# Attention window re-planned: the low-half steps of the xT and oT splits become their own steps, preparation and finishing steps move to other slots, and the next batch's key transpose gets a staging buffer

A Trainium2 kernel in raw Bass, reviewed for correctness before it was run.

## The reference

~~~python
import numpy as np
import jax
import jax.numpy as jnp
def _softmax(x, axis=-1):
    return jax.nn.softmax(x, axis=axis)
def _gelu(x):
    return jax.nn.gelu(x, approximate=True)
def _silu(x):
    return jax.nn.silu(x)
def _sigmoid(x):
    return jax.nn.sigmoid(x)
def _layernorm(x, axis=-1, eps=1e-05):
    m = jnp.mean(x, axis=axis, keepdims=True)
    v = jnp.var(x, axis=axis, keepdims=True)
    return (x - m) / jnp.sqrt(v + eps)
def _scatter_add(tgt, idx, src, axis=0):
    return tgt.at[idx].add(src)
def _segment_sum(src, seg, n):
    return jax.ops.segment_sum(src, seg, n)
kernel_name = 'mk_prb_d1_jaxref_r8_a1d580'
def setup_inputs(seed: int=0):
    np.random.seed(seed)
    _w = jnp.asarray
    def _L0_attn_setup():
        import jax, jax.numpy as jnp
        import numpy as np
        N_EMBED = 256
        N_HEAD = 16
        HEAD_DIM = N_EMBED // N_HEAD
        BATCH, SEQ = (2, 256)
        def _rotate_half(t):
            d = t.shape[-1] // 2
            x1, x2 = (t[..., :d], t[..., d:])
            return jnp.concatenate([-x2, x1], axis=-1)
        key = jax.random.key(seed)
        k1, k2, k3 = jax.random.split(key, 3)
        x = jax.random.normal(k1, (BATCH, SEQ, N_EMBED), dtype=jnp.float32)
        w_attn = jax.random.normal(k2, (N_EMBED, (N_HEAD + 2) * HEAD_DIM), dtype=jnp.float32) * N_EMBED ** (-0.5)
        w_out = jax.random.normal(k3, (N_EMBED, N_EMBED), dtype=jnp.float32) * N_EMBED ** (-0.5)
        return {'x': x, 'w_attn': w_attn, 'w_out': w_out}
    _L0_attn_in = _L0_attn_setup()
    def _L0_ffn_setup():
        import jax, jax.numpy as jnp
        import numpy as np
        TOP_K = 8
        NUM_EXPERTS = 32
        key = jax.random.key(seed)
        k1, k2, k3, k4, k5 = jax.random.split(key, 5)
        B, S, D, M, E = (4, 128, 256, 96, NUM_EXPERTS)
        return {'hidden_states': jax.random.normal(k1, (B, S, D), dtype=jnp.float32), 'gate_kernel': jax.random.normal(k2, (D, E), dtype=jnp.float32) * 0.02, 'gate_proj': jax.random.normal(k3, (E, D, M), dtype=jnp.float32) * 0.02, 'up_proj': jax.random.normal(k4, (E, D, M), dtype=jnp.float32) * 0.02, 'down_proj': jax.random.normal(k5, (E, M, D), dtype=jnp.float32) * 0.02}
    _L0_ffn_in = _L0_ffn_setup()
    _d = {'L0_attn_x': _L0_attn_in['x'], 'L0_attn_w_attn': _L0_attn_in['w_attn'], 'L0_attn_w_out': _L0_attn_in['w_out'], 'L0_ffn_gate_kernel': _L0_ffn_in['gate_kernel'], 'L0_ffn_gate_proj': _L0_ffn_in['gate_proj'], 'L0_ffn_up_proj': _L0_ffn_in['up_proj'], 'L0_ffn_down_proj': _L0_ffn_in['down_proj']}
    _x0 = _d['L0_attn_x']
    _d['L0_attn_x'] = jax.random.normal(jax.random.fold_in(jax.random.key(seed), 1), (4, 512, 256), dtype=_x0.dtype)
    del _x0
    return _d
def reference(L0_attn_x, L0_attn_w_attn, L0_attn_w_out, L0_ffn_gate_kernel, L0_ffn_gate_proj, L0_ffn_up_proj, L0_ffn_down_proj):
    def _L0_attn_ref(x, w_attn, w_out):
        import jax, jax.numpy as jnp
        import numpy as np
        N_EMBED = 256
        N_HEAD = 16
        HEAD_DIM = N_EMBED // N_HEAD
        BATCH, SEQ = (2, 256)
        def _rotate_half(t):
            d = t.shape[-1] // 2
            x1, x2 = (t[..., :d], t[..., d:])
            return jnp.concatenate([-x2, x1], axis=-1)
        B, T, E = x.shape
        H, hd = (N_HEAD, HEAD_DIM)
        qkv = x @ w_attn
        q = qkv[..., :H * hd].reshape(B, T, H, hd).transpose(0, 2, 1, 3)
        k = qkv[..., H * hd:(H + 1) * hd].reshape(B, T, 1, hd).transpose(0, 2, 1, 3)
        v = qkv[..., (H + 1) * hd:].reshape(B, T, 1, hd).transpose(0, 2, 1, 3)
        pos = 10000.0 ** ((-2.0 * jnp.arange(0, hd, 2, dtype=jnp.float32) - 1.0) / hd)
        angles = jnp.arange(T, dtype=jnp.float32)[:, None] * pos[None, :]
        rot = jnp.concatenate([angles, angles], axis=-1)
        cos, sin = (jnp.cos(rot), jnp.sin(rot))
        q = q * cos + _rotate_half(q) * sin
        k = k * cos + _rotate_half(k) * sin
        scores = jnp.matmul(q, jnp.swapaxes(k, -1, -2)) * hd ** (-0.5)
        attn = jax.nn.softmax(scores, axis=-1)
        out = jnp.matmul(attn, v)
        out = out.transpose(0, 2, 1, 3).reshape(B, T, E)
        return out @ w_out
    def _L0_ffn_ref(hidden_states, gate_kernel, gate_proj, up_proj, down_proj):
        import jax, jax.numpy as jnp
        import numpy as np
        TOP_K = 8
        NUM_EXPERTS = 32
        B, S, D = hidden_states.shape
        T = B * S
        x2d = hidden_states.reshape(T, D)
        router_logits = x2d @ gate_kernel
        routing_weights = jax.nn.softmax(router_logits, axis=-1)
        routing_weights, selected_experts = jax.lax.top_k(routing_weights, TOP_K)
        routing_weights = routing_weights / jnp.sum(routing_weights, axis=-1, keepdims=True)
        flat_experts = selected_experts.reshape(-1)
        sort_idx = jnp.argsort(flat_experts)
        token_rows = sort_idx // TOP_K
        sorted_inputs = jnp.take(x2d, token_rows, axis=0)
        group_sizes = jnp.bincount(flat_experts, length=NUM_EXPERTS).astype(jnp.int32)
        w0 = jax.lax.ragged_dot(sorted_inputs, gate_proj, group_sizes, preferred_element_type=jnp.float32)
        w1 = jax.lax.ragged_dot(sorted_inputs, up_proj, group_sizes, preferred_element_type=jnp.float32)
        inter = jax.nn.silu(w0) * w1
        expert_out = jax.lax.ragged_dot(inter, down_proj, group_sizes, preferred_element_type=jnp.float32)
        unsorted = jnp.take(expert_out, jnp.argsort(sort_idx), axis=0)
        per_token = unsorted.reshape(T, TOP_K, D)
        output = jnp.einsum('BKE,BK->BE', per_token.astype(jnp.float32), routing_weights.astype(jnp.float32))
        return output.reshape(B, S, D)
    x = L0_attn_x
    xn = _layernorm(x, axis=-1)
    x = x + _L0_attn_ref(xn, L0_attn_w_attn, L0_attn_w_out) + _L0_ffn_ref(xn, L0_ffn_gate_kernel, L0_ffn_gate_proj, L0_ffn_up_proj, L0_ffn_down_proj)
    return x
_drawn_inputs = setup_inputs
def setup_inputs(seed=0):
    import zlib
    import numpy as np
    out = dict(_drawn_inputs(seed))
    spreads = {}
    factors = {'L0_ffn_gate_kernel': 8.0,
     'L0_ffn_gate_proj': 8.0,
     'L0_ffn_up_proj': 8.0,
     'L0_ffn_down_proj': 8.0,
     'L0_attn_w_out': 2.686}
    for name, (base, spread) in spreads.items():
        noise = np.random.default_rng([zlib.crc32(name.encode()), seed]).standard_normal(out[name].shape)
        drawn = base * np.exp(spread * noise) if base else spread * noise
        out[name] = jnp.asarray(drawn.astype(out[name].dtype))
    for name, factor in factors.items():
        out[name] = (out[name] * factor).astype(out[name].dtype)
    return out
~~~

## The kernel before

This version passed the check below.

Parts that the change does not touch are left out, as marked.

~~~python
from contextlib import ExitStack
import numpy as np
import concourse.bass as bass
from concourse import mybir
F32 = mybir.dt.float32
F32R = mybir.dt.float32r
BF16 = mybir.dt.bfloat16
FP16 = mybir.dt.float16
ALU = mybir.AluOpType
ACT = mybir.ActivationFunctionType
AX = mybir.AxisListType
P = 128
NB, T, D = 4, 512, 256
BLK = T // P
DC = D // P
H, HD = 16, 16
HALF = HD // 2
NQK = (H + 1) * HD
NQKV = (H + 2) * HD
E, M, TOPK = 32, 96, 8
NPROJ = NQKV + E
HID = E * M
NCH = HID // P
GE = 4
GH = GE * M
GC = GH // P
NG = E // GE
HS = 64
KS = 3 * HD
KM = KS + 2
PAIRS = H // 2
VW = 32
SCALE = HD ** -0.5
EPS = 1e-5
RINGS = 3
RING_OFF = ("norm", "xn", "rope", "split", "route", "exp", "pv", "m", "div", "next")
def prologue_steps():
    steps = ["norm", "xn", "xT0", "xT1", "proj0", "proj1", "proj2", "proj3", "rope0", "rope1", "rope2", "split0",
             "kT", "qT0", "qT1"]
    steps += [f"S0.{s}" for s in range(2 * BLK)] + ["m0", "split1", "qT2", "route0"]
    steps += [f"S1.{s}" for s in range(2 * BLK)]
    steps.insert(steps.index("S1.5"), "qmT0")
    for n in (1, 2, 3):
        steps.insert(steps.index(f"S1.{2 * n}"), f"route{n}")
    return [(0, name) for name in steps + ["wT", "next"]]
PREPARE = {(0, 1): ["norm"], (0, 5): ["xn"], (1, 3): ["xT0", "xT1"], (1, 6): ["proj0", "proj1"], (2, 3): ["proj2", "proj3"],
           (2, 5): ["rope0"], (2, 7): ["rope1"], (3, 2): ["rope2"], (3, 1): ["route0"], (3, 4): ["route1"],
           (3, 6): ["route2"], (4, 1): ["route3"], (4, 2): ["split0"], (5, 3): ["wT"], (5, 7): ["kT"],
           (6, 6): ["split1"]}
FINISH = {(1, 6): ["oT0"], (1, 7): ["oT1"], (2, 6): ["out0"], (3, 6): ["out1"]}
def window_plan(first=False, last=False):
    def pair(u):
        return u // PAIRS, u % PAIRS
    slots = []
    for u in range(PAIRS):
        (ds, ps), (dq, pq), (dm, pm), (dp, pp), (dt, pt) = (pair(u + n) for n in (2, 3, 1, -1, -2))
        at = {0: [(0, "exp0"), (0, "exp1")], 1: [(dp, f"pv{pp}.0")], 2: [(dt, f"turn{pt}")],
              3: [(0, "exp2"), (0, "exp3"), (dt, f"div{pt}")], 4: [(dm, f"qmT{pm}")], 5: [(dp, f"pv{pp}.1")], 7: [(dq, f"qT{pq}")]}
        steps = []
        for n in range(2 * BLK):
            before = at.get(n, []) if n in (0, 3) else []
            if n == 0:
                before = [(dm, f"m{pm}")] + before
            steps += before + [(ds, f"S{ps}.{n}")] + ([] if before else at.get(n, []))
            steps += [(1, name) for name in PREPARE.get((u, n), [])]
            steps += [(-1, name) for name in FINISH.get((u, n), [])]
        if u == PAIRS - 1:
            steps.append((1, "next"))
        slots.append([(ahead, name) for ahead, name in steps
                      if not (first and ahead < 0) and not (last and ahead > 0)])
    return slots
def on_ring(name):
    return not name.startswith(RING_OFF)
def ring_order(steps, banks=None):
    order, uses = {}, [0] * RINGS
    for place, step in enumerate(st for st in steps if on_ring(st[1])):
        bank = banks[step][0] if banks else place % RINGS
        order[step] = bank, uses[bank], place
        uses[bank] += 1
    return order, uses
PROLOGUE = prologue_steps()
EPILOGUE = [(-1, name) for name in "turn6 div6 pv7.0 pv7.1 turn7 div7 oT0 oT1 out0 out1".split()]
FIRST_PLAN, PLAN, LAST_PLAN = window_plan(first=True), window_plan(), window_plan(last=True)
ORDER0, USES0 = ring_order(PROLOGUE)
ORDER, USES = ring_order(sum(PLAN, []))
FIRST_ORDER, FIRST_USES = ring_order(sum(FIRST_PLAN, []), ORDER)
LAST_ORDER, LAST_USES = ring_order(sum(LAST_PLAN, []))
END_ORDER, END_USES = ring_order(EPILOGUE)
USED0 = [USES0[i] + FIRST_USES[i] - USES[i] for i in range(RINGS)]
ALL_USES = [USED0[i] + USES[i] * (NB - 1) + LAST_USES[i] + END_USES[i] for i in range(RINGS)]
def program(nc, x, w_attn, w_out, gate_kernel, gate_proj, up_proj, down_proj, cos, sin, ident, sel, out):
    down_rows = down_proj.rearrange("e m d -> (e m) d")
    xT_dram = nc.dram_tensor("xT_spill", (NB, P, 2 * DC * T), F32, kind="Internal").ap()
    acc_dram = nc.dram_tensor("acc_spill", (NB, P, BLK * D), F32, kind="Internal").ap()
    with ExitStack() as ctx:
        def sb(name, shape, dt=F32, where=ctx):
            return where.enter_context(nc.sbuf_tensor(name, shape, dt))
        def psum(name, shape):
            return ctx.enter_context(nc.psum_tensor(name, shape, F32))
        def sems(names):
            return [ctx.enter_context(nc.semaphore(name)) for name in names.split()]
# ... lines 102 to 110 left out
        wa_hi, wa_lo = (sb(n, [P, DC, NPROJ], F32R, ph1) for n in ("wa_hi", "wa_lo"))
        wo_hi, wo_lo = (sb(n, [P, DC, D], F32R, ph1) for n in ("wo_hi", "wo_lo"))
        xs = sb("xs", [P, BLK, D], where=ph1)
        xn = sb("xn", [P, BLK, D], where=ph1)
        bn = sb("bn", [P, BLK, 6], where=ph1)
        mv = sb("mv", [P, BLK, 2], where=ph1)
        veps = sb("veps", [P, BLK], where=ph1)
        rstd = sb("rstd", [P, BLK], where=ph1)
        mhalf = sb("mhalf", [P, BLK], where=ph1)
        xT = sb("xT", [P, 2, DC, T], F32R, ph1)
        qkv = sb("qkv", [P, BLK, NPROJ], where=ph1)
        rot_c = sb("rot_c", [P, BLK, NQK], where=ph1)
        rot_s = sb("rot_s", [P, BLK, NQK], where=ph1)
        qa = sb("qa", [P, BLK, H, HS], where=ph1)
        ka = sb("ka", [P, BLK, 2, HS], where=ph1)
        kT_new = sb("kT_new", [P, T], F32R, ph1)
        kT_cur = sb("kT_cur", [P, T], F32R, ph1)
        v_new = sb("v_new", [P, BLK, VW], where=ph1)
        v_cur = sb("v_cur", [P, BLK, VW], where=ph1)
        qT = sb("qT", [P, 2, T], F32R, ph1)
        qmT = sb("qmT", [P, 2, T], F32R, ph1)
        nmax = sb("nmax", [P, 2, BLK, 2], where=ph1)
        lmax = sb("lmax", [P, BLK], where=ph1)
        ex = sb("ex", [P, BLK, E], where=ph1)
        top8 = sb("top8", [P, BLK, TOPK], where=ph1)
        rest = sb("rest", [P, BLK, E], where=ph1)
        nsum = sb("nsum", [P, BLK], where=ph1)
        nrec = sb("nrec", [P, BLK], where=ph1)
        wgt = sb("wgt", [P, BLK, E], where=ph1)
        w3 = sb("w3", [P, BLK, 3 * E], BF16, ph1)
        probs = sb("probs", [P, 2, BLK, 2, T], where=ph1)
# ... lines 142 to 144 left out
        o_tok = sb("o_tok", [P, BLK, D], where=ph1)
        oT = sb("oT", [P, 2, DC, T], F32R, ph1)
        acc = sb("acc", [P, BLK, D], where=ph1)
        ph1.close()
# ... lines 149 to 151 left out
        act_g = sb("act_g", [P, 2, T])
        hid = sb("hid", [P, 2, T])
        h_hi, h_lo = sb("h_hi", [P, 2, T], F32R), sb("h_lo", [P, 2, T], F32R)
        dT = sb("dT", [P, DC, T])
        acc2 = sb("acc2", [P, BLK, D])
        ring = [psum(f"ring{i}", [P, T]) for i in range(RINGS)]
        sT = [psum(f"sT{i}", [P, 2, T]) for i in range(2)]
        pv = psum("pv", [P, T])
        gate_ps, up_ps, down_ps, wgt_ps, turn_ps = ring, (sT[0][:, 0, :], sT[0][:, 1, :]), sT[1], pv, ring[2]
        consts_in, w_in, wa_hi_done, wo_hi_done, wa_split, wo_split, fixed, identb_done = sems(
            "consts_in w_in wa_hi_done wo_hi_done wa_split wo_split fixed identb_done")
        (waited_apart,) = sems("waited_apart")
        x_in, bn_done, mv_done, veps_done, rstd_done, xn_done, xThi_done, xT_out = sems(
            "x_in bn_done mv_done veps_done rstd_done xn_done xThi_done xT_out")
        ring_full, ring_taken = (sems(" ".join(f"ring_{what}{i}" for i in range(RINGS))) for what in ("full", "taken"))
        rotc_done, rots_done, rot_done, qhi_done, qa_done, khi_done, ka_done, v_done, kT_cur_done, v_cur_done = sems(
            "rotc_done rots_done rot_done qhi_done qa_done khi_done ka_done v_done kT_cur_done v_cur_done")
        lmax_done, lsub_done, ex_done, top8_done, rest_done, nsum_done, nrec_done, selneg_done, wgt_done = sems(
            "lmax_done lsub_done ex_done top8_done rest_done nsum_done nrec_done selneg_done wgt_done")
        w3a_done, w3r_done, w3b_done, w3_done, mhi_done, m_done = sems(
            "w3a_done w3r_done w3b_done w3_done mhi_done m_done")
        (ov_done,) = sems("ov_done")
        sT_full, exp_done, pv_full, pvs_done, orec_done, norm_done, oThi_done = sems(
            "sT_full exp_done pv_full pvs_done orec_done norm_done oThi_done")
        acc_in, acc_out = sems("acc_in acc_out")
        stage_in = sems("stage_in0 stage_in1 stage_in2")
        hi_done, lo_done = sems("hi_done lo_done")
        xT2_in, acc2_in, gate_full, up_full, wps_full, silu_done, gu_done, hid_done, hhi_done, hlo_done = sems(
            "xT2_in acc2_in gate_full up_full wps_full silu_done gu_done hid_done hhi_done hlo_done")
        down_used, dT_done, turn_full, turn_taken, out_done = sems(
            "down_used dT_done turn_full turn_taken out_done")
        PRO = (ORDER0, lambda bank: 0, 0)
        def middle(b, back):
            return ORDER, lambda bank: USES[bank] * b + (USED0[bank] - USES[bank] * back), back
        def win_at(b):
# ... lines 187 to 193 left out
            return middle(b, 0), middle(b, 1)
        def ring_use(win, ahead, name):
            for order_, before, back in win:
                if (ahead + back, name) in order_:
                    bank, n, _ = order_[ahead + back, name]
                    return bank, before(bank) + n
            raise KeyError(name)
        def ring_wait(eng, which, win, ahead, names, but=None):
            latest = {}
            for name in sorted(names.split(), key=lambda name: next(
# ... lines 204 to 229 left out
        W_HILO = {"g": (g_hi, g_lo), "u": (u_hi, u_lo), "d": (d_hi, d_lo)}
# ... lines 231 to 241 left out
        def _(sp):
# ... lines 243 to 268 left out
            def spill_xT(win, j, ahead):
                ring_wait(sp, ring_taken, win, ahead, "xT0 xT1")
                sp.dma_start(row(xT_dram, j), xT[:].rearrange("p a c t -> p (a c t)").bitcast(F32)).then_inc(xT_out, 16)
            def spill_acc(i):
                ring_wait(sp, ring_taken, win_at(i + 1), -1, "out0 out1")
                sp.dma_start(row(acc_dram, i), acc[:].rearrange("p b d -> p (b d)")).then_inc(acc_out, 16)
            sp.dma_start(xs[:], tok(x, 0)).then_inc(x_in, 16)
# ... lines 276 to 330 left out
        def _(pool):
# ... lines 332 to 340 left out
            k_both = rc[:, :, H, :].unsqueeze(2).to_broadcast([P, BLK, 2, HD])
            def table(which, lo, hi):
                return cs[:, which, :, lo:hi].unsqueeze(2).to_broadcast([P, BLK, H + 1, hi - lo])
            def step(win, b, u, j, ahead, name):
                if name == "norm":
                    wait_apart(pool, mv_done, BLK * j + BLK)
                    nc.gpsimd.tensor_scalar(veps[:], mv[:, :, 1], EPS, None, ALU.add).then_inc(veps_done, 1)
                    pool.wait_ge(veps_done, j + 1)
                    pool.wait_ge(xn_done, BLK * j)
# ... lines 350 to 352 left out
                elif name == "rope0":
                    ring_wait(pool, ring_taken, win, ahead, "proj0 proj1 proj2 proj3")
                    pool.wait_ge(qhi_done, 4 * j)
                    pool.wait_ge(qa_done, 2 * j)
                    nc.gpsimd.tensor_tensor(rc, xv, table(0, 0, HD), ALU.mult).then_inc(rotc_done, 1)
                elif name == "rope1":
                    nc.gpsimd.tensor_tensor(rs[:, :, :, 0:HALF], xv[:, :, :, HALF:HD], table(1, 0, HALF),
                                            ALU.mult).then_inc(rots_done, 1)
                    nc.gpsimd.tensor_tensor(rs[:, :, :, HALF:HD], xv[:, :, :, 0:HALF], table(1, HALF, HD),
                                            ALU.mult).then_inc(rots_done, 1)
                elif name == "rope2":
                    pool.wait_ge(rotc_done, j + 1)
                    pool.wait_ge(rots_done, 2 * j + 2)
                    nc.gpsimd.tensor_tensor(rot_c[:], rot_c[:], rot_s[:], ALU.add).then_inc(rot_done, 1)
                elif name == "split0" or name == "split1":
                    half = int(name[5:])
                    if half == 0:
                        wait_apart(pool, rot_done, j + 1)
                        nc.gpsimd.tensor_copy(ka[:, :, :, 0:HD].bitcast(F32R), k_both).then_inc(khi_done, 1)
                        nc.gpsimd.tensor_copy(ka[:, :, :, 2 * HD:3 * HD].bitcast(F32R), k_both).then_inc(khi_done, 1)
                        pool.wait_ge(khi_done, 2 * j + 2)
                        nc.gpsimd.tensor_tensor(ka[:, :, :, HD:2 * HD].bitcast(F32R), k_both, ka[:, :, :, 0:HD],
                                                ALU.subtract).then_inc(ka_done, 1)
                    q, parts = rotated(half)
                    pool.wait_ge(qhi_done, 4 * j + 2 * half + 2)
                    nc.gpsimd.tensor_tensor(parts[:, :, :, 2 * HD:3 * HD].bitcast(F32R), q, parts[:, :, :, 0:HD],
                                            ALU.subtract).then_inc(qa_done, 1)
                    if half and u is None:
                        split_wo()
                elif name.startswith("m"):
# ... lines 383 to 388 left out
                    for bank, k in latest.items():
                        pool.wait_ge(ring_taken[bank], k + 1)
                    pool.sem_inc(waited_apart, 1)
                    nc.gpsimd.tensor_copy(m_hi.bitcast(F32R), nmax[:, p % 2, :, :]).then_inc(mhi_done, 1)
# ... lines 393 to 413 left out
            def split_group(n):
                raw, hi, lo = group_at(n)
                pool.wait_ge(hi_done, n + 1)
                nc.gpsimd.tensor_tensor(lo, raw, hi.bitcast(F32), ALU.subtract).then_inc(lo_done, 1)
            def split_wa():
                pool.wait_ge(wa_hi_done, 1)
# ... lines 420 to 441 left out
        def _(act):
            def take(win, ahead, name, dst, src=None):
                bank, n = ring_use(win, ahead, name)
                act.wait_ge(ring_full[bank], n + 1)
                nc.scalar.activation(dst, ring[bank][:] if src is None else src(ring[bank]), ACT.Copy
                                     ).then_inc(ring_taken[bank], 1)
            def step(win, b, u, j, ahead, name):
                if name.startswith("xT"):
# ... lines 450 to 452 left out
                    act.wait_ge(xT_out, 16 * j)
                    nc.scalar.activation(xT[:, 0, c, :], ring[bank][:], ACT.Copy).then_inc(xThi_done, 1)
                elif name.startswith("proj"):
                    k = int(name[4:])
                    if k == 0:
                        act.wait_ge(rot_done, j)
                        act.wait_ge(lsub_done, j)
                        act.wait_ge(v_done, j)
                    take(win, ahead, name, qkv[:, k, :], lambda bank: bank[:, 0:NPROJ])
                elif name == "rope0":
                    ring_wait(act, ring_taken, win, ahead, "proj0 proj1 proj2 proj3")
                    act.wait_ge(v_cur_done, j)
                    act.wait_ge(fixed, 6)
                    nc.scalar.activation(v_new[:, :, 0:HD], qkv[:, :, NQK:NQKV], ACT.Copy).then_inc(v_done, 1)
                elif name.startswith("split"):
                    half = int(name[5:])
                    q, parts = rotated(half)
                    act.wait_ge(rot_done, j + 1)
                    if ahead:
                        ring_wait(act, ring_full, win, 0, f"qmT{(half + 1) * PAIRS // 2 - 1}")
                    for k in range(2):
                        nc.scalar.activation(parts[:, :, :, k * HD:(k + 1) * HD].bitcast(F32R), q, ACT.Copy
                                             ).then_inc(qhi_done, 1)
                elif name == "route0":
                    act.wait_ge(lsub_done, j + 1)
                    nc.scalar.activation(ex[:], ex[:], ACT.Exp).then_inc(ex_done, 1)
                elif name == "kT":
                    act.wait_ge(kT_cur_done, j)
                    take(win, ahead, name, kT_new[:])
                elif name == "wT":
                    take(win, ahead, name, wT3[:, bass.ds(j * T, T)], lambda bank: bank[0:3 * E, 0:T // 2].bitcast(BF16))
                elif name.startswith("qT"):
                    take(win, ahead, name, qT[:, int(name[2:]) % 2, :])
                elif name.startswith("qmT"):
                    take(win, ahead, name, qmT[:, int(name[3:]) % 2, :])
                elif name.startswith("exp"):
                    exp(b, u, int(name[3:]))
                    if isinstance(b, int) and b == 0 and name == "exp3":
                        split_group(u)
                elif name.startswith("pv") and name.endswith(".1"):
                    p = int(name[2:-2])
                    act.wait_ge(pv_full, PAIRS * j + p + 1)
                    nc.scalar.activation(pvs[:, p % 2, :], pv[:], ACT.Copy).then_inc(pvs_done, 1)
                    if p == PAIRS - 1 and not (isinstance(b, int) and b == NB):
                        take_v(b)
                elif name == "next" and u is None:
                    take_v(0)
                elif name.startswith("oT"):
                    ring_wait(act, ring_full, win, ahead, name)
                    nc.scalar.activation(oT[:, 0, int(name[2:]), :], ring[ring_use(win, ahead, name)[0]][:], ACT.Copy
                                         ).then_inc(oThi_done, 1)
            def exp(b, u, kb):
                n = BLK * u + kb
                act.wait_ge(sT_full, BLK * PAIRS * b + n + 1)
                if kb == 0:
                    act.wait_ge(pv_full, max(u - 1, 0) if isinstance(b, int) and b == 0 else
                                PAIRS * b + u - 1)
                nc.scalar.activation(probs[:, u % 2, kb, :, :], sT[n % 2][:], ACT.Exp, scale=SCALE).then_inc(exp_done, 1)
            def take_v(b):
                if isinstance(b, int) and b == 0:
                    act.wait_ge(v_done, 1)
                nc.scalar.activation(v_cur[:], v_new[:], ACT.Copy).then_inc(v_cur_done, 1)
            def split_group(n):
                raw, hi, lo = group_at(n)
# ... lines 517 to 528 left out
            def hidden_hi(b, c):
                act.wait_ge(hid_done, NCH * b + c + 1)
                act.wait_ge(down_used, NCH * b + max(c - 1, 0))
                nc.scalar.activation(h_hi[:, c % 2, :], hid[:, c % 2, :], ACT.Copy).then_inc(hhi_done, 1)
            def experts(b, split=False):
                for c in range(NCH + 1):
                    if c < NCH:
                        silu(b, c)
                    if c:
                        hidden_hi(b, c - 1)
                        if split and (c - 1) % GC < 2 and (c - 1) // GC + 1 < NG:
                            split_group(order["ud"[(c - 1) % GC], (c - 1) // GC + 1])
                act.wait_ge(down_used, NCH * b + NCH)
# ... lines 542 to 546 left out
            split_group(order["d", 0])
            experts(0, split=True)
            with act.Fori(1, NB) as b:
                experts(b)
        @block.vector
        def _(dve):
            def step(win, b, u, j, ahead, name):
                if name == "norm":
                    dve.wait_ge(x_in, 16 * j + 16)
                    for k in range(BLK):
                        nc.vector.bn_stats(bn[:, k, :], xs[:, k, :]).then_inc(bn_done, 1)
                    dve.wait_ge(xn_done, BLK * j)
                    wait_apart(dve, bn_done, BLK * j + BLK)
                    for k in range(BLK):
                        nc.vector.bn_aggr(mv[:, k, :], bn[:, k, :]).then_inc(mv_done, 1)
                elif name == "xn":
                    dve.wait_ge(rstd_done, j + 1)
                    for k in range(BLK):
                        nc.vector.tensor_scalar(xn[:, k, :], xs[:, k, :], mv[:, k, 0:1], rstd[:, k:k + 1],
                                                ALU.subtract, ALU.mult).then_inc(xn_done, 1)
                elif name.startswith("xT"):
                    c = int(name[2:])
                    bank, n = ring_use(win, ahead, name)
                    dve.wait_ge(xThi_done, DC * j + c + 1)
                    nc.vector.tensor_tensor(xT[:, 1, c, :], ring[bank][:], xT[:, 0, c, :].bitcast(F32),
                                            ALU.subtract).then_inc(ring_taken[bank], 1)
                elif name == "route0":
                    logits = qkv[:, :, NQKV:NPROJ]
                    ring_wait(dve, ring_taken, win, ahead, "proj0 proj1 proj2 proj3")
                    dve.wait_ge(w3_done, j)
                    nc.vector.tensor_reduce(lmax[:], logits, AX.X, ALU.max).then_inc(lmax_done, 1)
                    dve.wait_ge(lmax_done, j + 1)
                    nc.vector.tensor_tensor(ex[:], logits, lmax[:].unsqueeze(2).to_broadcast([P, BLK, E]),
                                            ALU.subtract).then_inc(lsub_done, 1)
                elif name == "route1":
                    wait_apart(dve, ex_done, j + 1)
                    for k in range(BLK):
                        nc.vector.max(top8[:, k, :], ex[:, k, :]).then_inc(top8_done, 1)
                elif name == "route2":
                    wait_apart(dve, top8_done, BLK * j + BLK)
                    for k in range(BLK):
                        nc.vector.match_replace(out=rest[:, k, :], in_to_replace=top8[:, k, :], in_values=ex[:, k, :],
                                                imm_value=-1.0).then_inc(rest_done, 1)
                    nc.vector.tensor_reduce(nsum[:], top8[:], AX.X, ALU.add, negate=True).then_inc(nsum_done, 1)
                elif name == "route3":
                    dve.wait_ge(nsum_done, j + 1)
                    nc.vector.reciprocal(nrec[:], nsum[:]).then_inc(nrec_done, 1)
                    dve.wait_ge(rest_done, BLK * j + BLK)
                    nc.vector.scalar_tensor_tensor(out=wgt[:], in0=rest[:], scalar=0.0, in1=ex[:], op0=ALU.max,
                                                   op1=ALU.subtract).then_inc(selneg_done, 1)
                    dve.wait_ge(nrec_done, j + 1)
                    dve.wait_ge(selneg_done, j + 1)
                    nc.vector.tensor_tensor(wgt[:], wgt[:], nrec[:].unsqueeze(2).to_broadcast([P, BLK, E]),
                                            ALU.mult).then_inc(wgt_done, 1)
                elif name.startswith("S"):
                    p, s = map(int, name[1:].split("."))
                    bank, n = ring_use(win, ahead, name)
                    if s == 0 and not (isinstance(j, int) and PAIRS * j + p < 2):
                        dve.wait_ge(m_done, PAIRS * j + p - 1)
                    dve.wait_ge(ring_full[bank], n + 1)
                    nc.vector.tensor_reduce(nmax[:, p % 2, s // 2, s % 2:s % 2 + 1], ring[bank][:], AX.X, ALU.max,
                                            negate=True).then_inc(ring_taken[bank], 1)
                elif name.startswith("turn"):
                    p = int(name[4:])
                    bank, n = ring_use(win, ahead, name)
                    if not (isinstance(j, int) and PAIRS * j + p < 2):
                        dve.wait_ge(norm_done, PAIRS * j + p - 1)
                    dve.wait_ge(ring_full[bank], n + 1)
                    sums = ring[bank][:].rearrange("p (b k h v) -> p b h v k", b=BLK, k=2, h=2)
                    for h in range(2):
                        last = nc.vector.tensor_reduce(ov[:, p % 2, :, h, :], sums[:, :, h, 0:HD + 1, :], AX.X, ALU.add)
                        if h == 0:
                            last.then_inc(ov_done, 1)
                    last.then_inc(ring_taken[bank], 1)
                elif name.startswith("div"):
                    p = int(name[3:])
                    dve.wait_ge(ov_done, PAIRS * j + p + 1)
                    ring_wait(dve, ring_taken, win, ahead, f"turn{p}")
                    nc.vector.reciprocal(orec[:, p % 2, :, :], ov[:, p % 2, :, :, HD]).then_inc(orec_done, 1)
                elif name.startswith("oT"):
                    k, bank = int(name[2:]), ring_use(win, ahead, name)[0]
                    dve.wait_ge(oThi_done, DC * j + k + 1)
                    nc.vector.tensor_tensor(oT[:, 1, k, :], ring[bank][:], oT[:, 0, k, :].bitcast(F32),
                                            ALU.subtract).then_inc(ring_taken[bank], 1)
                elif name.startswith("out"):
                    k, bank = int(name[3:]), ring_use(win, ahead, name)[0]
                    if k == 0:
                        dve.wait_ge(acc_in, 16 * j + 16)
                    ring_wait(dve, ring_full, win, ahead, name)
                    at = slice(2 * k, 2 * k + 2)
                    nc.vector.tensor_tensor(acc[:, at, :], ring[bank][:].rearrange("p (b d) -> p b d", b=2), acc[:, at, :],
                                            ALU.add).then_inc(ring_taken[bank], 1)
                elif name == "next":
                    if u is None:
                        ring_wait(dve, ring_taken, win, ahead, "kT")
                    else:
                        dve.wait_ge(sT_full, BLK * PAIRS * j)
                    nc.vector.tensor_copy(kT_cur[:], kT_new[:].bitcast(F32)).then_inc(kT_cur_done, 1)
            windows(dve, step)
            def experts(b):
                for c in range(NCH):
                    k = NCH * b + c
                    dve.wait_ge(silu_done, k + 1)
                    dve.wait_ge(up_full, k + 1)
                    dve.wait_ge(hlo_done, NCH * b + max(c - 1, 0))
                    nc.vector.tensor_tensor(hid[:, c % 2, :], up_ps[c % 2], act_g[:, c % 2, :],
                                            ALU.mult).then_inc(gu_done, 1)
                    dve.wait_ge(gu_done, k + 1)
                    dve.wait_ge(wps_full, k + 1)
                    nc.vector.tensor_tensor(hid[:, c % 2, :], hid[:, c % 2, :], wgt_ps[:], ALU.mult).then_inc(hid_done, 1)
                dve.wait_ge(down_used, NCH * b + NCH)
                dve.wait_ge(turn_full, 2 * b)
                nc.vector.tensor_copy(dT[:, 1, :], down_ps[:, 1, :]).then_inc(dT_done, 1)
                dve.wait_ge(acc2_in, 16 * b + 16)
                for half in range(2):
                    dve.wait_ge(turn_full, 2 * b + half + 1)
                    at = slice(2 * half, 2 * half + 2)
                    nc.vector.tensor_tensor(acc2[:, at, :], acc2[:, at, :],
                                            turn_ps[:].rearrange("p (b d) -> p b d", b=2), ALU.add).then_inc(turn_taken, 1)
            experts(0)
# ... lines 667 to 669 left out
        def _(pe):
# ... lines 671 to 674 left out
            def step(win, b, u, j, ahead, name):
# ... lines 676 to 683 left out
                if not (isinstance(n, int) and n == 0):
                    pe.wait_ge(ring_taken[use], n)
                if name.startswith("xT"):
                    c = int(name[2:])
# ... lines 688 to 692 left out
                elif name.startswith("proj"):
                    k = int(name[4:])
                    if k == 0:
                        ring_wait(pe, ring_taken, win, ahead, "xT0 xT1", but=use)
                    if isinstance(j, int) and j == 0:
                        pe.wait_ge(wa_split, 1)
# ... lines 699 to 702 left out
                elif name == "kT":
                    pe.wait_ge(ka_done, j + 1)
                    for k in range(BLK):
                        mm = pe.transpose(bank[:, k * P:(k + 1) * P], ka[:, k, :, :].rearrange("p t s -> p (t s)"), identf[:])
# ... lines 707 to 711 left out
                elif name.startswith("q"):
# ... lines 713 to 716 left out
                    elif p % (PAIRS // 2) == 0:
                        pe.wait_ge(qa_done, 2 * j + 2 * p // PAIRS + 1)
                    for k in range(BLK):
                        mm = pe.transpose(bank[:, k * P:(k + 1) * P],
                                          qa[:, k, 2 * p:2 * p + 2, :].rearrange("p h s -> p (h s)"), identf[:])
                elif name.startswith("turn"):
                    p = int(name[4:])
                    pe.wait_ge(pvs_done, PAIRS * j + p + 1)
                    for k in range(BLK):
                        mm = pe.transpose(bank[:, k * P:(k + 1) * P], pvs[:, p % 2, k * P:(k + 1) * P], identf[:])
                elif name.startswith("oT"):
                    c = int(name[2:])
                    if c == 0:
                        pe.wait_ge(norm_done, PAIRS * j + PAIRS)
                    for k in range(BLK):
                        mm = pe.transpose(bank[:, k * P:(k + 1) * P], o_tok[:, k, c * P:(c + 1) * P], identf[:])
                elif name.startswith("out"):
                    half = int(name[3:])
                    if half == 0:
                        pe.wait_ge(wo_split, 1)
                        ring_wait(pe, ring_taken, win, ahead, "oT0 oT1", but=use)
                    for k in range(2):
                        at = slice((2 * half + k) * P, (2 * half + k + 1) * P)
                        for c in range(DC):
                            mm = three(bank[:, k * D:(k + 1) * D], oT[:, 0, c, at], oT[:, 1, c, at],
                                       wo_hi[:, c, :], wo_lo[:, c, :], c == 0, c == DC - 1)
                else:
                    p, s = map(int, name[1:].split("."))
                    qb, lo = s // 2, HS * (s % 2)
                    if s == 0:
                        ring_wait(pe, ring_taken, win, ahead, "kT qT0" if p == 0 else f"qT{p}", but=use)
                    mm = pe.matmul(bank[:], qT[lo:lo + KS, p % 2, qb * P:(qb + 1) * P], kT_new[lo:lo + KS, :],
                                   start=True, stop=True, tile_position=(lo, 0))
                mm.then_inc(ring_full[use], 1)
            def scores(win, b, u, kb):
                n = BLK * u + kb
                if kb == 0:
                    ring_wait(pe, ring_taken, win, 0, f"qmT{u}")
                    if u == 0:
                        pe.wait_ge(kT_cur_done, b + 1)
                if not (isinstance(b, int) and BLK * PAIRS * b + n < 2):
                    pe.wait_ge(exp_done, BLK * PAIRS * b + n - 1)
                for h in range(2):
                    lo = HS * h
                    mm = pe.matmul(sT[n % 2][:, h, :], kT_cur[lo:lo + KM, kb * P:(kb + 1) * P], qmT[lo:lo + KM, u % 2, :],
                                   start=True, stop=True, tile_position=(lo, 0))
                mm.then_inc(sT_full, 1)
            def probs_v(b, p, half):
                kbs = (2 * half, 2 * half + 1)
                if half == 0:
                    pe.wait_ge(exp_done, BLK * PAIRS * b + BLK * (p + 1))
                    if not (isinstance(b, int) and PAIRS * b + p == 0):
                        pe.wait_ge(pvs_done, PAIRS * b + p)
                    if p == 0:
                        pe.wait_ge(v_cur_done, b + 1)
                for kb in kbs:
                    for h in range(2):
# ... lines 774 to 795 left out
            for bank in range(RINGS):
                pe.wait_ge(ring_taken[bank], ALL_USES[bank])
            def experts(b):
                pe.wait_ge(xT2_in, 16 * b + 16)
# ... lines 800 to 822 left out
_INS = ["L0_attn_x", "L0_attn_w_attn", "L0_attn_w_out", "L0_ffn_gate_kernel", "L0_ffn_gate_proj", "L0_ffn_up_proj",
        "L0_ffn_down_proj"]
def _constants():
# ... lines 826 to 830 left out
    return {
# ... lines 832 to 834 left out
        "sel": np.tile(np.repeat(np.eye(E, dtype=np.float16), M, axis=1), (3, 1)),
    }
def kernel(**inputs):
# ... lines 838 to 844 left out
    for name, a in {**given, **_constants()}.items():
        arrays[f"in_{name}_dram"] = a
        args.append(nc.dram_tensor(f"in_{name}_dram", a.shape, _mybir.dt.from_np(a.dtype), kind="ExternalInput").ap())
    out = nc.dram_tensor("out_0_dram", (NB, T, D), _mybir.dt.float32, kind="ExternalOutput").ap()
# ... lines 849 to 852 left out
~~~

## The change

The schedule is spread out so that the PE does not sit waiting on a ring bank while ACT and then DVE work on it. DVE's subtraction for the low part of `xT` and `oT` becomes a separate step, `lo.xT*` or `lo.oT*`, placed one or two score blocks after the transpose, and `qT` moves one block earlier. The next batch's key transpose moves to the start of slot 5, while pair 7 still scores against `kT_new`. It therefore lands in a new buffer `kT_next`, and a DVE step `kS` copies it into `kT_new` after the last score of the old batch, signalled by `kT_new_done`.

~~~diff
--- before.py
+++ after.py
@@ -32,31 +32,32 @@
 VW = 32
 SCALE = HD ** -0.5
 EPS = 1e-5
 RINGS = 3
-RING_OFF = ("norm", "xn", "rope", "split", "route", "exp", "pv", "m", "div", "next")
+RING_OFF = ("norm", "xn", "rope", "split", "route", "exp", "pv", "m", "div", "lo",
+            "kS", "next")
 def prologue_steps():
-    steps = ["norm", "xn", "xT0", "xT1", "proj0", "proj1", "proj2", "proj3", "rope0", "rope1", "rope2", "split0",
-             "kT", "qT0", "qT1"]
+    steps = ["norm", "xn", "xT0", "lo.xT0", "xT1", "lo.xT1", "proj0", "proj1", "proj2", "proj3", "rope0", "rope1", "rope2", "split0",
+             "kT", "kS", "qT0", "qT1"]
     steps += [f"S0.{s}" for s in range(2 * BLK)] + ["m0", "split1", "qT2", "route0"]
     steps += [f"S1.{s}" for s in range(2 * BLK)]
     steps.insert(steps.index("S1.5"), "qmT0")
     for n in (1, 2, 3):
         steps.insert(steps.index(f"S1.{2 * n}"), f"route{n}")
     return [(0, name) for name in steps + ["wT", "next"]]
-PREPARE = {(0, 1): ["norm"], (0, 5): ["xn"], (1, 3): ["xT0", "xT1"], (1, 6): ["proj0", "proj1"], (2, 3): ["proj2", "proj3"],
-           (2, 5): ["rope0"], (2, 7): ["rope1"], (3, 2): ["rope2"], (3, 1): ["route0"], (3, 4): ["route1"],
-           (3, 6): ["route2"], (4, 1): ["route3"], (4, 2): ["split0"], (5, 3): ["wT"], (5, 7): ["kT"],
-           (6, 6): ["split1"]}
-FINISH = {(1, 6): ["oT0"], (1, 7): ["oT1"], (2, 6): ["out0"], (3, 6): ["out1"]}
+PREPARE = {(0, 1): ["norm"], (0, 5): ["xn"], (0, 7): ["xT0"], (1, 1): ["lo.xT0"], (1, 3): ["xT1"], (1, 4): ["lo.xT1"],
+           (2, 2): ["proj0"], (2, 5): ["proj1"], (2, 7): ["proj2"], (3, 1): ["proj3"], (3, 2): ["rope0"],
+           (3, 5): ["rope1"], (4, 1): ["rope2"], (4, 3): ["route0"], (4, 5): ["route1", "split0"], (4, 7): ["route2"],
+           (5, 1): ["kT"], (5, 2): ["route3"], (5, 7): ["kS"], (6, 3): ["wT"], (6, 6): ["split1"]}
+FINISH = {(1, 6): ["oT0"], (1, 7): ["lo.oT0"], (2, 3): ["oT1"], (2, 4): ["lo.oT1"], (3, 3): ["out0"], (3, 6): ["out1"]}
 def window_plan(first=False, last=False):
     def pair(u):
         return u // PAIRS, u % PAIRS
     slots = []
     for u in range(PAIRS):
         (ds, ps), (dq, pq), (dm, pm), (dp, pp), (dt, pt) = (pair(u + n) for n in (2, 3, 1, -1, -2))
         at = {0: [(0, "exp0"), (0, "exp1")], 1: [(dp, f"pv{pp}.0")], 2: [(dt, f"turn{pt}")],
-              3: [(0, "exp2"), (0, "exp3"), (dt, f"div{pt}")], 4: [(dm, f"qmT{pm}")], 5: [(dp, f"pv{pp}.1")], 7: [(dq, f"qT{pq}")]}
+              3: [(0, "exp2"), (0, "exp3"), (dt, f"div{pt}")], 4: [(dm, f"qmT{pm}")], 5: [(dp, f"pv{pp}.1")], 6: [(dq, f"qT{pq}")]}
         steps = []
         for n in range(2 * BLK):
             before = at.get(n, []) if n in (0, 3) else []
             if n == 0:
@@ -78,9 +79,9 @@
         order[step] = bank, uses[bank], place
         uses[bank] += 1
     return order, uses
 PROLOGUE = prologue_steps()
-EPILOGUE = [(-1, name) for name in "turn6 div6 pv7.0 pv7.1 turn7 div7 oT0 oT1 out0 out1".split()]
+EPILOGUE = [(-1, name) for name in "turn6 div6 pv7.0 pv7.1 turn7 div7 oT0 lo.oT0 oT1 lo.oT1 out0 out1".split()]
 FIRST_PLAN, PLAN, LAST_PLAN = window_plan(first=True), window_plan(), window_plan(last=True)
 ORDER0, USES0 = ring_order(PROLOGUE)
 ORDER, USES = ring_order(sum(PLAN, []))
 FIRST_ORDER, FIRST_USES = ring_order(sum(FIRST_PLAN, []), ORDER)
@@ -122,9 +123,9 @@
         rot_c = sb("rot_c", [P, BLK, NQK], where=ph1)
         rot_s = sb("rot_s", [P, BLK, NQK], where=ph1)
         qa = sb("qa", [P, BLK, H, HS], where=ph1)
         ka = sb("ka", [P, BLK, 2, HS], where=ph1)
-        kT_new = sb("kT_new", [P, T], F32R, ph1)
+        kT_next, kT_new = (sb(n, [P, T], F32R, ph1) for n in ("kT_next", "kT_new"))
         kT_cur = sb("kT_cur", [P, T], F32R, ph1)
         v_new = sb("v_new", [P, BLK, VW], where=ph1)
         v_cur = sb("v_cur", [P, BLK, VW], where=ph1)
         qT = sb("qT", [P, 2, T], F32R, ph1)
@@ -163,10 +164,10 @@
         (waited_apart,) = sems("waited_apart")
         x_in, bn_done, mv_done, veps_done, rstd_done, xn_done, xThi_done, xT_out = sems(
             "x_in bn_done mv_done veps_done rstd_done xn_done xThi_done xT_out")
         ring_full, ring_taken = (sems(" ".join(f"ring_{what}{i}" for i in range(RINGS))) for what in ("full", "taken"))
-        rotc_done, rots_done, rot_done, qhi_done, qa_done, khi_done, ka_done, v_done, kT_cur_done, v_cur_done = sems(
-            "rotc_done rots_done rot_done qhi_done qa_done khi_done ka_done v_done kT_cur_done v_cur_done")
+        rotc_done, rots_done, rot_done, qhi_done, qa_done, khi_done, ka_done, v_done, kT_new_done, kT_cur_done, v_cur_done = sems(
+            "rotc_done rots_done rot_done qhi_done qa_done khi_done ka_done v_done kT_new_done kT_cur_done v_cur_done")
         lmax_done, lsub_done, ex_done, top8_done, rest_done, nsum_done, nrec_done, selneg_done, wgt_done = sems(
             "lmax_done lsub_done ex_done top8_done rest_done nsum_done nrec_done selneg_done wgt_done")
         w3a_done, w3r_done, w3b_done, w3_done, mhi_done, m_done = sems(
             "w3a_done w3r_done w3b_done w3_done mhi_done m_done")
@@ -476,10 +477,10 @@
                 elif name == "route0":
                     act.wait_ge(lsub_done, j + 1)
                     nc.scalar.activation(ex[:], ex[:], ACT.Exp).then_inc(ex_done, 1)
                 elif name == "kT":
-                    act.wait_ge(kT_cur_done, j)
-                    take(win, ahead, name, kT_new[:])
+                    act.wait_ge(kT_new_done, j)
+                    take(win, ahead, name, kT_next[:])
                 elif name == "wT":
                     take(win, ahead, name, wT3[:, bass.ds(j * T, T)], lambda bank: bank[0:3 * E, 0:T // 2].bitcast(BF16))
                 elif name.startswith("qT"):
                     take(win, ahead, name, qT[:, int(name[2:]) % 2, :])
@@ -563,11 +564,10 @@
                     dve.wait_ge(rstd_done, j + 1)
                     for k in range(BLK):
                         nc.vector.tensor_scalar(xn[:, k, :], xs[:, k, :], mv[:, k, 0:1], rstd[:, k:k + 1],
                                                 ALU.subtract, ALU.mult).then_inc(xn_done, 1)
-                elif name.startswith("xT"):
-                    c = int(name[2:])
-                    bank, n = ring_use(win, ahead, name)
+                elif name.startswith("lo.xT"):
+                    c, bank = int(name[5:]), ring_use(win, ahead, name[3:])[0]
                     dve.wait_ge(xThi_done, DC * j + c + 1)
                     nc.vector.tensor_tensor(xT[:, 1, c, :], ring[bank][:], xT[:, 0, c, :].bitcast(F32),
                                             ALU.subtract).then_inc(ring_taken[bank], 1)
                 elif name == "route0":
@@ -622,10 +622,10 @@
                     p = int(name[3:])
                     dve.wait_ge(ov_done, PAIRS * j + p + 1)
                     ring_wait(dve, ring_taken, win, ahead, f"turn{p}")
                     nc.vector.reciprocal(orec[:, p % 2, :, :], ov[:, p % 2, :, :, HD]).then_inc(orec_done, 1)
-                elif name.startswith("oT"):
-                    k, bank = int(name[2:]), ring_use(win, ahead, name)[0]
+                elif name.startswith("lo.oT"):
+                    k, bank = int(name[5:]), ring_use(win, ahead, name[3:])[0]
                     dve.wait_ge(oThi_done, DC * j + k + 1)
                     nc.vector.tensor_tensor(oT[:, 1, k, :], ring[bank][:], oT[:, 0, k, :].bitcast(F32),
                                             ALU.subtract).then_inc(ring_taken[bank], 1)
                 elif name.startswith("out"):
@@ -635,12 +635,14 @@
                     ring_wait(dve, ring_full, win, ahead, name)
                     at = slice(2 * k, 2 * k + 2)
                     nc.vector.tensor_tensor(acc[:, at, :], ring[bank][:].rearrange("p (b d) -> p b d", b=2), acc[:, at, :],
                                             ALU.add).then_inc(ring_taken[bank], 1)
+                elif name == "kS":
+                    ring_wait(dve, ring_taken, win, ahead, "kT")
+                    nc.vector.tensor_copy(kT_new[:], kT_next[:].bitcast(F32)).then_inc(kT_new_done, 1)
                 elif name == "next":
-                    if u is None:
-                        ring_wait(dve, ring_taken, win, ahead, "kT")
-                    else:
+                    dve.wait_ge(kT_new_done, j + 1)
+                    if u is not None:
                         dve.wait_ge(sT_full, BLK * PAIRS * j)
                     nc.vector.tensor_copy(kT_cur[:], kT_new[:].bitcast(F32)).then_inc(kT_cur_done, 1)
             windows(dve, step)
             def experts(b):
@@ -743,9 +745,11 @@
                 else:
                     p, s = map(int, name[1:].split("."))
                     qb, lo = s // 2, HS * (s % 2)
                     if s == 0:
-                        ring_wait(pe, ring_taken, win, ahead, "kT qT0" if p == 0 else f"qT{p}", but=use)
+                        ring_wait(pe, ring_taken, win, ahead, f"qT{p}", but=use)
+                        if p == 0:
+                            pe.wait_ge(kT_new_done, j + 1)
                     mm = pe.matmul(bank[:], qT[lo:lo + KS, p % 2, qb * P:(qb + 1) * P], kT_new[lo:lo + KS, :],
                                    start=True, stop=True, tile_position=(lo, 0))
                 mm.then_inc(ring_full[use], 1)
             def scores(win, b, u, kb):
~~~

## The check

The check is the build for the chip, then a run in the instruction-level simulator with its race detector on. The run must end, and the outputs must be finite and agree with the reference within bounds. The ways it can end:

A. it passes
B. a data race: two accesses to the same memory (SBUF, PSUM or DRAM) that nothing orders, a PSUM bank conflict among them
C. a semaphore race: a wait that different increments can meet, or an increment or clear that is not ordered with a wait and can change what the wait sees
D. deadlock or hang: instructions wait on each other for ever, whether the build finds the cycle, the simulator stops, or the run times out
E. NaN or inf turns up in an output or on the way
F. wrong values: finite, but they differ from the reference by more than the check allows
G. a read of memory that was never written or still holds another tile's data, or an access out of bounds
H. the build refuses the kernel: no space, an operand or instruction that the hardware rules do not allow, or a check of the builder such as low-precision accumulation
I. the chip stops the program with an error

## The review, before the run

**Ring deadlock, the first risk.** Three PSUM banks rotate. The bank of `xT0` is now released only at `lo.xT0`, so no DVE step before that may need a refill of the same bank. Numbering the ring steps of a full window gives:
- `xT0` is place 11 (bank 2). `lo.xT0` follows S3.1 (13). The next bank-2 fill is S3.2 (14), which comes after it.
- `xT1` is 17 (bank 2). `lo.xT1` follows `qmT2` (19). The next bank-2 fill is S3.5 (20). This is tight but correct.
- `oT0` is 23 (bank 2). `lo.oT0` follows S3.7 (24). The next fill is S4.1 (26).
- `oT1` is 31 (bank 1). `lo.oT1` follows `qmT3` (33). The next fill is S4.5 (34).

The first window keeps these banks and only drops steps, so it is no tighter. The last window rotates afresh: `oT0` 21 and S4.1 24 share bank 0, `oT1` 28 and S4.5 31 share bank 1, and both `lo` steps lie between. In the prologue and epilogue each `lo` directly follows its transpose. A window still has 100 ring uses, since `"lo"` and `"kS"` are in `RING_OFF`. The restart at bank 0 after S1.7 (99) waits only on an earlier DVE step.

**Names.** `name[3:]` and `name[5:]` give the right bank and index. "lo.*" and "kS" match no other branch shown; DVE's `startswith("S")` does not catch "kS".

**kT_next.** ACT writes it after `act.wait_ge(kT_new_done, j)`, so the copy of batch j-1 is done. DVE reads it after `ring_wait(dve, ring_taken, ..., "kT")`. The transpose fills all 128 rows and 512 columns.

**kT_new.**
- `kS` sits at (5,7), after S7.7. DVE has by then waited on `ring_full` for S7.7, the PE's last read of the old keys.
- S0.0 in slot 6 waits `kT_new_done >= j+1`.
- `next` waits for the same count before reading. The earlier `next` read is ordered before the following `kS` through `kT_cur_done`, the PE scores and `ring_full`.
- Counts: one increment in the prologue, one per window; window b needs b+2 at its end and gets it.

**o_tok.** `oT1` now runs after `div0` of the new batch. `oT1` reads columns 128–255, pairs 4–7, while `div0` writes pair 0. `div4` comes in slot 6 behind `turn4`, which the PE issues after `oT1`. `oT0` is ordered before `div0` through `turn0`, `ov_done` and `orec_done`.

**qT one block earlier.** `qT{u+3}` and S{u+2}.7 use opposite halves. The last reader of the overwritten half, S{u+1}, precedes it on the PE, and ACT waits for `ring_full`.

**xT.** ACT's write waits `xT_out >= 16*j`, and DVE follows `xThi_done`. `proj0` shares bank 2 with both transposes, so its own bank wait covers what `but=use` skips.

**Moved preparation.** `proj0` to `proj3` precede `rope0`; `rope2` (4,1) precedes `split0` (4,5), which precedes `kT` (5,1) and `qT0` (5,6). `route3` (5,2) precedes `wT` (6,3). ACT's wait for `qmT3` or `qmT7` still points backwards in the order. Each wait visible in the code refers to an earlier step.

**PSUM sharing.** ACT's read of an xT or oT bank ends before DVE's, through `xThi_done` or `oThi_done`.

**Numerics.** `kS` copies already rounded float32r values by the same form that fills `kT_cur`. Nothing else changes arithmetically.

**Space.** `kT_next` costs 2 KiB per partition. Summing visible phase-one buffers and the likely hidden ones gives about 196 KiB against the roughly 208 KiB usable that the Trainium skill's SBUF page states. One semaphore is added to about 80.

**Least trusted place.** The hidden phase boundary and SP stream: buffers after `kT_new` shift by 2 KiB under the expert-phase tensors, and `xT0` at (0,7) needs the previous spill a little sooner. PE's wait on `ALL_USES` suggests a general barrier, and the spill belongs to the preceding window.

Chances: A 83%, B 5%, C 2%, D 4%, E 0.5%, F 1.5%, G 1%, H 2.5%, I 0.5%.

Forecast: A.

## The result

The version passed the check.

## An earlier try

An earlier version of this change deadlocked:

~~~text
DeadlockException: Deadlock detected!
simulate(): machine quiescent with 19 timeline(s) still parked — deadlock:
  core 0 I-102: parked on SemWait { wait: SyncWait { sync_type: semaphore, id: 121, ant_name: Some("ring_taken1"), wait_mode: sem_ge_imm, wait_value: Some(57), wait_reg: None }, receive_overhead_ns: 0 }
  core 0 I-1270: parked on SemWait { wait: SyncWait { sync_type: semaphore, id: 118, ant_name: Some("ring_full1"), wait_mode: sem_ge_reg, wait_value: None, wait_reg: Some("Activation_tmp_1249") }, receive_overhead_ns: 8 }
  core 0 I-1272: parked on DeviceAcquire { device: Engine { engine: Activation, component: WAIT_STAGE }, role: OTHER, parts: DeviceParts { mask: 65535, mode: 0 } }
  core 0 I-2477: parked on SemWait { wait: SyncWait { sync_type: semaphore, id: 119, ant_name: Some("ring_full2"), wait_mode: sem_ge_reg, wait_value: None, wait_reg: Some("DVE_tmp_2474") }, receive_overhead_ns: 7 }
  core 0 I-2479: parked on DeviceAcquire { device: Engine { engine: DVE, component: WAIT_STAGE }, role: OTHER, parts: DeviceParts { mask: 65535, mode: 0 } }
[cut]
~~~

From that version to this one:

~~~diff
--- before.py
+++ after.py
@@ -39,22 +39,22 @@
     steps = ["norm", "xn", "xT0", "lo.xT0", "xT1", "lo.xT1", "proj0", "proj1", "proj2", "proj3", "rope0", "rope1", "rope2", "split0",
              "kT", "kS", "qT0", "qT1"]
     steps += [f"S0.{s}" for s in range(2 * BLK)] + ["m0", "split1", "qT2", "route0"]
     steps += [f"S1.{s}" for s in range(2 * BLK)]
     steps.insert(steps.index("S1.5"), "qmT0")
     for n in (1, 2, 3):
         steps.insert(steps.index(f"S1.{2 * n}"), f"route{n}")
     return [(0, name) for name in steps + ["wT", "next"]]
 PREPARE = {(0, 1): ["norm"], (0, 5): ["xn"], (0, 7): ["xT0"], (1, 1): ["lo.xT0"], (1, 3): ["xT1"], (1, 4): ["lo.xT1"],
-           (2, 2): ["proj0"], (2, 4): ["proj1"], (2, 6): ["proj2"], (3, 1): ["proj3"], (3, 2): ["rope0"],
+           (2, 2): ["proj0"], (2, 5): ["proj1"], (2, 7): ["proj2"], (3, 1): ["proj3"], (3, 2): ["rope0"],
            (3, 5): ["rope1"], (4, 1): ["rope2"], (4, 3): ["route0"], (4, 5): ["route1", "split0"], (4, 7): ["route2"],
            (5, 1): ["kT"], (5, 2): ["route3"], (5, 7): ["kS"], (6, 3): ["wT"], (6, 6): ["split1"]}
-FINISH = {(1, 6): ["oT0"], (1, 7): ["lo.oT0"], (2, 3): ["oT1"], (2, 5): ["lo.oT1"], (3, 3): ["out0"], (3, 6): ["out1"]}
+FINISH = {(1, 6): ["oT0"], (1, 7): ["lo.oT0"], (2, 3): ["oT1"], (2, 4): ["lo.oT1"], (3, 3): ["out0"], (3, 6): ["out1"]}
 def window_plan(first=False, last=False):
     def pair(u):
         return u // PAIRS, u % PAIRS
     slots = []
     for u in range(PAIRS):
         (ds, ps), (dq, pq), (dm, pm), (dp, pp), (dt, pt) = (pair(u + n) for n in (2, 3, 1, -1, -2))
         at = {0: [(0, "exp0"), (0, "exp1")], 1: [(dp, f"pv{pp}.0")], 2: [(dt, f"turn{pt}")],
               3: [(0, "exp2"), (0, "exp3"), (dt, f"div{pt}")], 4: [(dm, f"qmT{pm}")], 5: [(dp, f"pv{pp}.1")], 6: [(dq, f"qT{pq}")]}
         steps = []
~~~

## Which parts matter

Each of these was run through the same check:

- the change without its part at lines 36 to 39 (from `RING_OFF = ("norm", "xn", "rope", "split", "route", "exp", "pv", "m", `) of the kernel before: was refused by the build ("ValueError: invalid literal for int() with base 10: 'o' /   line 782, in _: windows(pe, step) /   line 217, in windows: window(0, FIRST_PLAN)")
- the change without its part at lines 639 to 747 (from `elif name == "next":`) of the kernel before: read memory that it had not written, or went out of bounds ("RuntimeError: Attempt to read data for sbuf tensor kT_new (id: 32) accessed memory that's uninitialized")

## Why

**Ring banks, the place an earlier try decides.** `lo.xT*` and `lo.oT*` now release the bank that their transpose filled. The PE must not meet another fill of that bank while DVE still has to pass, before the release, a step that the PE fills then or later.

In the earlier try slot 2 ran `oT1` (place 31, bank 1), S4.4 (32, bank 2), `qmT3` (33, bank 0), `proj1` (34, bank 1), S4.5 (35, bank 2), then `lo.oT1`. In code order:
- The PE reaches `proj1` and needs the release of `oT1`, which DVE gives at `lo.oT1`.
- DVE reaches S4.5 first and needs `ring_full2`, which the PE gives after `proj1`.
- ACT, at `proj1`, needs `ring_full1`.

The log fits: DVE is parked on `ring_full2` and ACT on `ring_full1`. The PE's own line is not among those printed. The wait for `ring_taken1` at 57 fits SP's `spill_acc(0)`. Bank 1 has 9 prologue uses and 30 in the first window. `out1`, at place 52, is the eighteenth bank-1 use of window 1, and 39 + 18 = 57. So the stop lies in window 1 before `out1`. The first window drops the `oT` steps and could not show it.

In the passing version S4.5 takes place 34 in bank 1, `lo.oT1` stands before it at (2,4), and `proj1` follows at place 35 in bank 2. By the same count, moving only `proj1` to (2,5) would have left S4.5 ahead of `lo.oT1` in the same bank, and it would still stop. Moving only `lo.oT1` to (2,4) would have broken this cycle, because DVE has no step at `proj1`. Neither was run.

The other three releases also come before the next fill of their bank: `xT0` 11 then 14, `xT1` 17 then 20, `oT0` 23 then 26. The last window, which rotates afresh, has 21 then 24 and 28 then 31.

**Step names.** `lo.*` and `kS` must not count as ring steps. Without the part that extends `RING_OFF` (the prologue steps went with it) the build failed with "invalid literal for int() with base 10: 'o'". The PE's last branch had parsed `lo.xT0` as a score step: `name[1:]` begins with "o".

**Keys.** `kT` at (5,1) runs while S7.2 to S7.7 still need the old `kT_new`, so ACT drains into `kT_next`. `kS` at (5,7) comes after DVE has waited for S7.7's `ring_full`, and the PE reads nothing older later. The orders are:
- `act.wait_ge(kT_new_done, j)` before `kT_next` is written again.
- `ring_wait(dve, ring_taken, win, ahead, "kT")` before it is read.
- `pe.wait_ge(kT_new_done, j + 1)` before S0.0 of the next batch.
- `dve.wait_ge(kT_new_done, j + 1)` before `next` reads `kT_new`.

There is one increment in the prologue and one in each window that prepares another batch, so such a window b ends at b+2; with j = b+1 its PE and DVE waits on `kT_new_done` ask for b+2 and ACT's asks for b+1. Without the part from `elif name == "next":` the run stopped on an uninitialised read of `kT_new`: nothing shown but `kS` writes that buffer.

**Not settled.** The part left out there joins `kS`, the new `next` wait and the new PE wait, so it does not show what each wait does alone. Lines left out hold part of the SP stream and the phase boundary; the pass covers them only as a whole.

## On a chip

The simulator pass does not show speed. The check counts a PSUM bank conflict as a race, and none was reported; the code orders PE, ACT and DVE on each ring bank by `ring_full`, `xThi_done` or `oThi_done`, and `ring_taken`. The Trainium skill's VectorE page says that back-to-back DVE instructions do not protect a read after a write, and the code puts `dve.wait_ge(kT_new_done, j + 1)` between `kS` and `next`. No run on a chip is shown.

## The review in hindsight

The forecast was right, and the ring count was the main support: it gives the next fill for each of the four releases, above all "`oT1` is 31 (bank 1). `lo.oT1` follows `qmT3` (33). The next fill is S4.5 (34)." That is the release at which the earlier try stopped.

There is one real flaw in the stated rule: "no DVE step before that may need a refill of the same bank." Taken literally, the earlier try satisfies that rule and still deadlocks. There the bank-1 refill was `proj1`, which ACT drains, and DVE was held at S4.5 in bank 2 because the PE was stuck at `proj1`. The check carried out was stricter, that the bank's next fill by any step comes after the release, and it would have caught that version.

"Least trusted place" named the hidden phase boundary and the SP stream. The two-place gap after `oT1` was the more fragile spot, since the earlier try, with `proj1` and S4.5 before `lo.oT1`, closed a cycle there; `xT1` has the same gap.

The key-buffer trace and the `kT_new_done` counts were sound, save that the last window adds no increment. The run without the `kS` part agrees that the copy is needed; it does not test the counts.

## What to carry to other kernels

When the release of a rotating buffer becomes its own later step, list the steps with their bank numbers and check the next fill of that bank by any step, whichever engine drains it. Then check that no wait of the releasing engine before the release needs, directly or through another engine, something the filling engine does at or after that fill, even in another bank. Count again after every inserted or moved step that takes a bank, because it can shift the banks of later ones. Count the steady window too, since a shortened first window may drop the steps that form the cycle.
